# A change to a kernel

A Trainium2 kernel in raw Bass. Each change is traced through the code before it is run; then its result is given, and at the end why.

## The inputs

From the reference program:

~~~python
kernel_name = 'mk_metaformer_d1_conv_nhwc768_r4_41262d'
~~~

The reference program's inputs, by name, type and shape:

~~~text
x: float32 [4, 32, 32, 192]
L0_conv_Wq: float32 [192, 192]
L0_conv_bq: float32 [192]
L0_conv_Wk: float32 [192, 192]
L0_conv_bk: float32 [192]
L0_conv_Wv: float32 [192, 192]
L0_conv_bv: float32 [192]
L0_conv_Wp: float32 [192, 192]
L0_conv_bp: float32 [192]
L0_conv_rel_h: float32 [63, 16]
L0_conv_rel_w: float32 [63, 16]
L0_ffn_w1: float32 [768, 192]
L0_ffn_b1: float32 [768]
L0_ffn_alpha_w1: float32 [768]
L0_ffn_alpha_a1: float32 [192]
L0_ffn_w2: float32 [192, 768]
L0_ffn_b2: float32 [192]
L0_ffn_alpha_w2: float32 [192]
L0_ffn_alpha_a2: float32 [768]
~~~

## The kernel

This version passes the check below. Parts that the changes do not touch are left out, as marked.

~~~python
from contextlib import ExitStack
import concourse.bass as bass
from concourse import mybir
F32 = mybir.dt.float32
F16 = mybir.dt.float16
BF16 = mybir.dt.bfloat16
ALU = mybir.AluOpType
ACT = mybir.ActivationFunctionType
AX_X = mybir.AxisListType.X
P = 128
BATCH, GRID, C = 4, 32, 192
SEQ = GRID * GRID
TOKENS = BATCH * SEQ
NH = 12
HD = C // NH
QUAD = 4
NQUAD = NH // QUAD
QC = QUAD * HD
UNITS = BATCH * NQUAD
REL = 2 * GRID - 1
HALF = C // 2
GROUP = 512
TILES = GROUP // P
# ... lines 24 to 26 left out
KT = SEQ // P
SLOT = 32
PER = 8
CHUNKS = GRID // PER
BLK = GRID // 2
MAGIC = 1.5 * 2.0 ** 23
QN, QP = -8.0, 7.0
def need(eng, sem, value):
    if not isinstance(value, int) or value > 0:
        eng.wait_ge(sem, value)
class Group:
    def __init__(self, it, s):
        self.it, self.s, self.n = it, s, it * 2 + s
        self.first = isinstance(it, int) and self.n == 0
        self.last = isinstance(it, int) and self.n == GROUPS - 1
    def after(self, k):
        return Group(self.it + (self.s + k) // 2, (self.s + k) % 2)
# ... lines 44 to 47 left out
class Phase:
# ... lines 49 to 55 left out
    def sb(self, name, shape, dt):
        return self.stack.enter_context(self.nc.sbuf_tensor(f"{self.name}_{name}", shape, dt))
    def ps(self, name, shape, dt):
        return self.stack.enter_context(self.nc.psum_tensor(f"{self.name}_{name}", shape, dt))
    def sem(self, name):
        return self.stack.enter_context(self.nc.semaphore(f"{self.name}_{name}"))
    def block(self):
        return self.stack.enter_context(self.nc.Block())
def make_identity(pool, tile, cleared, done):
# ... lines 65 to 67 left out
    pool.affine_select(out=tile[:, :], in_=tile[:, :], compare_op=ALU.not_equal, fill=1.0, base=0,
                       pattern=[[-1, n]], channel_multiplier=1).then_inc(done, 1)
class Keep:
    def __init__(self, nc, stack, name):
        self.nc, self.stack, self.name = nc, stack, name
    sb, sem = Phase.sb, Phase.sem
class Operands(Keep):
    VARIANTS = 5
# ... lines 76 to 85 stand in the diff
        self.mix_q = [kept] + [self.sb(f"mix_q{i}", [P, self.VARIANTS, QUAD, SEQ], F16) for i in (1, 2)]
# ... lines 87 to 92 stand in the diff
        self.loaded = [self.sem(f"loaded{i}") for i in range(3)]
        early, late = (m[:, :, :, :].rearrange("p v j t -> p (v j t)") for m in self.mix_q[1:])
        tokens = BATCH * SEQ
        self.q_parts = [early[:, i * tokens:(i + 1) * tokens].rearrange("p (b t) -> p b t", b=BATCH) for i in range(NQUAD)]
        self.row_table = early[:, NQUAD * tokens:NQUAD * tokens + 2 * GRID * P]
        self.stage = [late[:, i * 2 * tokens:(i + 1) * 2 * tokens].rearrange("p (h b t) -> p h b t", h=2, b=BATCH) for i in range(2)]
        self.parts_area = late[:, 0:12 * GROUP]
        self.spare = late[:, 4 * tokens:].bitcast(F32)
        first = self.mix_q[0][:, :, :, :].bitcast(F32).rearrange("p v j t -> p (v j t)")
        self.full_area, first = first[:, 0:6 * GROUP], first[:, 6 * GROUP:]
        self.diff_area, self.weight_area = first[:, 0:CHUNKS * PER * P], first[:, CHUNKS * PER * P:]
        self.last_stored = self.sem("last_stored")
    def make_consts(self, pool, hot_a, hot_b, ones):
        consts, const_step, sum_pick = self.consts, self.const_step, self.sum_pick
        make_identity(pool, self.ident, const_step, consts)
        pool.memset(sum_pick[:, :], 0.0).then_inc(const_step, 1)
# ... lines 109 to 115 stand in the diff
        block = BLK * BLK
        marks = []
        for upper in (0, 2 * block):
            marks.append((hot_a, upper, block, cols))
            marks.append((hot_a, upper + block, block, rows))
            marks.append((hot_b, upper + block, block, cols))
        marks += [(hot_b, 2 * block, block, rows), (hot_b, 0, P, rows), (hot_b, P, P, rows)]
        for tile, at, n, pattern in marks:
# ... lines 124 to 133 stand in the diff
        for at, hot, n in rows:
            sp.dma_start(self.mix_k[0][at:at + n, :, :], hot[0:n, :].unsqueeze(1).to_broadcast([n, QUAD, SEQ])).then_inc(self.hot_out, 16)
    def copy_hot(self, sp):
# ... lines 137 to 142 stand in the diff
            src = self.qk_dram[bass.ds(image, 1), chunk, part, half * QC:(half + 1) * QC, :]
            return src.rearrange("b (d j) t -> (b d) (j t)", d=HD)
        for r, part in enumerate((0, 0, 1, 1)):
            src = q_or_k(0, part).unsqueeze(1).to_broadcast([HD, self.VARIANTS, QUAD * SEQ])
            sp.dma_start(self.mix_q[i][r * HD:(r + 1) * HD, :, :, :].rearrange("p v j t -> p v (j t)"), src).then_inc(self.loaded[i], 16)
        for r, part in enumerate((0, 1, 0, 1)):
            sp.dma_start(self.mix_k[i][r * HD:(r + 1) * HD, :, :].rearrange("p j t -> p (j t)"), q_or_k(1, part)).then_inc(self.loaded[i], 16)
        sp.dma_start(self.v_u[i][:, :, :, :].rearrange("p k h e -> p k (h e)"),
                     self.v_dram[bass.ds(image, 1), :, :, i * QUAD * SLOT:(i + 1) * QUAD * SLOT].rearrange("b p k e -> (b p) k e")).then_inc(self.loaded[i], 16)
    def load_bias(self, sp, u, i):
        ROW, COL = 0, 1
        a_parts = ((3, COL, 0), (0, ROW, 0), (1, COL, 0), (2, ROW, BLK))
        b_parts = ((3, ROW, 0), (4, ROW, BLK // 2), (0, COL, BLK), (1, ROW, BLK), (2, COL, BLK))
        for part in range(2):
            for at, n, fill in ((self.A_AT + part * BLK, BLK, a_parts), (self.B_AT + part * (BLK - 1), BLK - 1, b_parts)):
                for variant, t, first in fill:
                    src = self.bias_dram[bass.ds(u, 1), part, t, first * QUAD:(first + n) * QUAD, :]
                    src = src.rearrange("u (r j) q -> (u r) (j q)", j=QUAD)
                    if fill is a_parts and variant == 3:
                        sp.dma_start(self.mix_q[i][at:at + n, 3:5, :, :].rearrange("p v j t -> p v (j t)"),
                                     src.unsqueeze(1).to_broadcast([n, 2, QUAD * SEQ])).then_inc(self.loaded[i], 16)
                        continue
                    sp.dma_start(self.mix_q[i][at:at + n, variant, :, :].rearrange("p j t -> p (j t)"), src).then_inc(self.loaded[i], 16)
class FfnInputs(Keep):
    N_PARAMS = 3 + NH
    def __init__(self, nc, stack, area, x, wp, bp, b1, b2, att_dram):
        super().__init__(nc, stack, "fi")
        self.wp, self.bp, self.b1, self.b2, self.att_dram = wp, bp, b1, b2, att_dram
# ... lines 171 to 177 left out
        self.params_in, self.wp_zeroed = self.sem("params_in"), self.sem("wp_zeroed")
        self.x_loaded = [self.sem(f"x_loaded{s}") for s in range(2)]
        self.att_loaded = [self.sem(f"att_loaded{s}") for s in range(2)]
    def clear(self, pool):
        pool.memset(self.wp_sb[:, :, :], 0.0).then_inc(self.wp_zeroed, 1)
# ... lines 183 to 185 left out
    def load_wp(self, sp):
        sp.wait_ge(self.wp_zeroed, 1)
        for quad in range(NQUAD):
            for head in range(QUAD):
                r = (quad * QUAD + head) * HD
                sp.dma_start(self.wp_sb[head * SLOT:head * SLOT + HD, quad, :], self.wp[r:r + HD, :]).then_inc(self.params_in, 16)
    def load(self, sp, g):
        sp.dma_start(self.att[g.s][:, :, :], self.att_dram[bass.ds(g.n, 1), :, :, :].rearrange("n p g t -> (n p) g t")).then_inc(self.att_loaded[g.s], 16)
# ... lines 194 to 196 left out
class RelTables(Keep):
    def __init__(self, nc, stack, ops, rel_h, rel_w):
# ... lines 199 to 202 left out
        self.rel_made, self.diff_done, self.tab_hi, self.tab_lo = (self.sem(n) for n in ("rel_made", "diff_done", "tab_hi", "tab_lo"))
# ... lines 204 to 208 left out
        self.mask_step, self.rel_in, self.own_made = (self.sem(n) for n in ("mask_step", "rel_in", "own_made"))
    def make_mask(self, pool):
# ... lines 211 to 213 left out
        pool.affine_select(out=own2[:, :, :], in_=own2[:, :, :], compare_op=ALU.not_equal, fill=1.0, base=0,
                           pattern=[[-QUAD, P // QUAD], [-1, QUAD]], channel_multiplier=1).then_inc(mask_step, 1)
    def load(self, sp):
        for t, src in enumerate((self.rel_h, self.rel_w)):
            for part in range(2):
                sp.dma_start(self.rel_rows[t][part * QC:(part + 1) * QC, :], src.unsqueeze(1).to_broadcast([HD, QUAD, REL])).then_inc(self.rel_in, 16)
# ... lines 220 to 241 left out
    def make_high(self, act, c):
        act.wait_ge(self.diff_done, c + 1)
        act.activation(self.table_part(c, 0), self.diff[c % CHUNKS][:, :, :], ACT.Copy).then_inc(self.tab_hi, 1)
# ... lines 245 to 247 left out
def phase_project(nc, x, wq, bq, wk, bk, wv, bv, tables, ops, prepare, qk_dram, v_dram):
    with Phase(nc, "pr") as ph:
        ident = ph.sb("ident", [P, P], F32)
# ... lines 251 to 270 left out
        weights_in = ph.sem("weights_in")
        zeroed, ident_made, consts_made, pool_consts = (ph.sem(n) for n in ("zeroed", "ident_made", "consts_made", "pool_consts"))
        x_loaded = [ph.sem(f"x_loaded{s}") for s in range(2)]
        stored = [ph.sem(f"stored{s}") for s in range(2)]
        stats_done, aggr_done, eps_done, pow_done = (ph.sem(n) for n in ("stats_done", "aggr_done", "eps_done", "pow_done"))
        newton, xn_done, xt_ready, t_done = (ph.sem(n) for n in ("newton", "xn_done", "xt_ready", "t_done"))
        qk_done, v_done, f32_done, hi_done, lo_done, v_out = (
            ph.sem(n) for n in ("qk_done", "v_done", "f32_done", "hi_done", "lo_done", "v_out"))
# ... lines 279 to 343 left out
        def _(dve):
            def normalise(g):
# ... lines 346 to 357 left out
                dve.tensor_tensor(r1, r0, r0, ALU.mult).then_inc(newton, 1)
                dve.wait_ge(newton, g.n * 3 + 1)
                dve.scalar_tensor_tensor(out=r2, in0=r1, scalar=-0.5, in1=var_eps[g.s][:, :], op0=ALU.mult, op1=ALU.mult).then_inc(newton, 1)
                dve.wait_ge(newton, g.n * 3 + 2)
                dve.scalar_tensor_tensor(out=r1, in0=r2, scalar=1.5, in1=r0, op0=ALU.add, op1=ALU.mult).then_inc(newton, 1)
# ... lines 363 to 369 left out
            dve.memset(s_qk[:, 1:2], HD ** -0.5).then_inc(consts_made, 1)
            dve.memset(s_qk[QC:P, 2:3], HD ** -0.5).then_inc(consts_made, 1)
# ... lines 372 to 379 left out
            def emit(g):
# ... lines 381 to 383 left out
                for c in range(3):
                    dve.wait_ge(qk_done, g.n * 3 + c + 1)
                    dve.tensor_scalar(full[g.s][:, c, :], qk_ps[c][:, :], b_qk[:, c:c + 1], s_qk[:, c:c + 1], ALU.add, ALU.mult).then_inc(f32_done, 1)
# ... lines 387 to 397 left out
        def _(act):
            def take_turned(g):
                act.wait_ge(t_done, g.n + 1)
                need(act, v_done, g.n - 1)
                act.activation(x_t[g.s][:, :, :], t_ps[0:HALF, :, :], ACT.Copy).then_inc(xt_ready, 1)
            take_turned(FIRST)
            def emit(g):
                need(act, stored[g.s], g.it * (16 * per_group))
                for c in range(3):
                    act.wait_ge(f32_done, g.n * 3 + c + 1)
                    act.activation(parts[g.s][:, c, 0, :], full[g.s][:, c, :], ACT.Copy).then_inc(hi_done, 1)
# ... lines 409 to 415 left out
        def _(pe):
            def turn(g):
                pe.wait_ge(xn_done, g.n + 1)
                need(pe, xt_ready, g.n)
                for t in range(TILES):
                    for h in range(2):
                        last = pe.transpose(t_ps[0:HALF, h, t * P:(t + 1) * P], x_n[g.s][:, t, h * HALF:(h + 1) * HALF], ident[:, :])
                last.then_inc(t_done, 1)
            pe.wait_ge(ident_made, 1)
# ... lines 425 to 441 left out
def phase_rel_bias(nc, tables, bias_dram, ops, prepare):
    RING = 3
    TURN_AFTER = 4
    with Phase(nc, "rb") as ph:
        q_parts = ops.q_parts
        hot_a, hot_b, ones = ph.sb("hot_a", [BLK, SEQ], F16), ph.sb("hot_b", [BLK, SEQ], F16), ph.sb("ones", [2, SEQ], F16)
        stage = ops.stage
        b_ps = [ph.ps(f"b_ps{i}", [P, PER, BATCH, GRID], F32) for i in range(RING)]
        mm_done, hi_done, lo_done = (ph.sem(n) for n in ("mm_done", "hi_done", "lo_done"))
        stored = [ph.sem("stored0"), ops.last_stored]
        prep = prepare(ph)
        block = ph.block()
        work = [(quad, t) for quad in range(NQUAD) for t in range(2)]
        chunks = CHUNKS
        @block.gpsimd
# ... lines 457 to 462 stand in the diff
                if i == 3:
                    sp.wait_ge(stored[0], 64)
                    sp.wait_ge(stored[1], 32)
                    ops.load_bias(sp, 0, 0)
                sp.wait_ge(hi_done, (i + 1) * chunks)
                sp.wait_ge(lo_done, (i + 1) * chunks)
                for part in range(2):
                    dst = bias_dram.rearrange("(b g) h t r q -> g h t r b q", g=NQUAD)[quad, part, t]
# ... lines 471 to 473 left out
                if i == 2:
                    sp.wait_ge(prep.quantised, 1)
                    ops.load_qkv(sp, 0, 0)
            sp.wait_ge(ops.hot_out, 16 * ops.N_HOT)
            sp.wait_ge(stored[0], 32 * NQUAD)
# ... lines 479 to 496 left out
        def spots(i, t, ch):
            half, first = divmod(ch * PER, BLK)
# ... lines 499 to 521 left out
        def _(dve):
            for i, (quad, t) in enumerate(work):
# ... lines 524 to 529 left out
                    for value, hi, lo in spots(i, t, ch):
                        last = dve.tensor_tensor(lo, value, hi, ALU.subtract)
                    last.then_inc(lo_done, 1)
                if i == 1:
                    prep.scales(dve)
                    prep.quantise(dve, 0)
                if i == 3:
                    prep.quantise(dve, 1)
# ... lines 538 to 544 stand in the diff
    PIECES = QUAD * KT * 2
    PER_STEP = PIECES // STEPS
# ... lines 547 to 559 stand in the diff
        inv_wide = [o[:, :].rearrange("p (a r) -> p a r", r=SLOT) for o in o_n]
# ... lines 561 to 572 stand in the diff
        block = ph.block()
        class Unit:
            def __init__(self, u, image, static):
                self.u, self.image, self.buf = u, image, static % 3
                self.quad = static % NQUAD
                self.turn = image
                self.first, self.last = isinstance(u, int) and u == 0, isinstance(u, int) and u == UNITS - 1
            def after(self, k):
                static = self.buf + k
                return Unit(self.u + k, self.image + static // 3, static)
        BEFORE_FIRST = Unit(-1, -1, -1)
        def each_unit(eng, emit):
            for u in range(UNITS):
                emit(Unit(u, u // NQUAD, u))
# ... lines 587 to 599 stand in the diff
                bank_of[use] = free.pop(0)
# ... lines 601 to 614 stand in the diff
                    if n == SUMS_AT[k]:
                        take("half", 1 - k)
                    if n == SPREAD_AT[k]:
                        free.append(bank_of["half", 1 - k])
        assign(1)
        assign(0)
        def r_bank(*use):
            return r_ps[bank_of[use]]
        def wait_bank(pe, unit, *use):
# ... lines 624 to 651 stand in the diff
            def load(unit):
                ops.load_qkv(sp, unit.image, unit.buf)
                ops.load_bias(sp, unit.u, unit.buf)
            def store(unit, half):
                sp.wait_ge(norm_done, unit.u * 2 + half + 1)
                dst = out_dram[bass.ds(unit.image * 2 + half, 1), :, unit.quad, :].rearrange("n p t -> (n p) t")
                sp.dma_start(dst, o_n[half][:, :]).then_inc(o_stored[half], 16)
            ops.copy_hot(sp)
            ops.load_qkv(sp, 0, 1)
            sp.wait_ge(ops.last_stored, 32 * NQUAD)
            ops.load_bias(sp, 1, 1)
            ffn_in.load_wp(sp)
            def emit(unit):
                if not unit.first:
# ... lines 666 to 671 left out
            sp.wait_ge(o_stored[0], 16 * UNITS)
            sp.wait_ge(o_stored[1], 16 * (UNITS - 1))
            ffn_in.load_biases(sp)
            ffn_in.load(sp, FIRST)
            ffn_in.load(sp, FIRST.after(1))
            store(Unit(UNITS - 1, BATCH - 1, UNITS - 1), 1)
            for half in range(2):
                sp.wait_ge(o_stored[half], 16 * UNITS)
        @block.tensor
        def _(pe):
            def piece(unit, at):
                owner, i = (unit, at) if at < PIECES else (unit.after(1), at - PIECES)
                j, kh = i // (2 * TILES) % QUAD, i % 2
                qt = i // (PIECES // 2) * TILES + i // 2 % TILES
                wait_bank(pe, unit, "piece", at)
# ... lines 687 to 700 stand in the diff
                step = unit.u * STEPS + n
                if j % 2 == 0:
                    need(pe, exp_done, step * 2 + pair - 1)
                keys, queries = slice(kt * P, (kt + 1) * P), slice(half * GROUP, (half + 1) * GROUP)
                last = pe.matmul(s_ps[pair][:, j % 2, :], mix_k[unit.buf][:, j, keys], mix_q[unit.buf][:, ops.VARIANT_OF[kt], j, queries],
                                 start=True, stop=True)
                if j % 2 == 1:
                    last.then_inc(scores_done, 1)
            def weigh(unit, n):
                half, at = divmod(n, KT)
                kt = TILE_ORDER[at]
                step = unit.u * STEPS + n
                pe.wait_ge(exp_done, step * 2 + 2)
                if at == 0:
                    need(pe, o_out, unit.u * 2 + half)
                for j in range(QUAD):
                    last = pe.matmul(o_ps[j * SLOT:(j + 1) * SLOT, :], v_u[unit.buf][:, kt, j, :], probs[n % PRING][:, j, :],
                                     start=(at == 0), stop=(at == KT - 1), tile_position=(0, j * SLOT))
                last.then_inc(pv_done, 1)
            def sums(unit, half):
                pe.wait_ge(o_out, unit.u * 2 + half + 1)
                need(pe, norm_done, unit.u * 2 + half)
                if not (unit.last and half == 1):
                    wait_bank(pe, unit.after(half), "half", half)
                for t in range(TILES):
                    last = pe.matmul(r_bank("half", half)[:, t * QUAD:(t + 1) * QUAD], o_sb[half][:, t * P:(t + 1) * P], sum_pick[:, :], start=True, stop=True)
                last.then_inc(sums_done, 1)
            def spread(unit, half):
                pe.wait_ge(wide_done, unit.u * 2 + half + 1)
                for t in range(TILES):
# ... lines 731 to 769 stand in the diff
                        if owner and n == SUMS_AT[1 - half]:
                            sums(owner, half)
                        if owner and n == SPREAD_AT[1 - half]:
                            spread(owner, half)
            each_unit(pe, emit)
            last = Unit(UNITS - 1, BATCH - 1, UNITS - 1)
            for n in range(STEPS - LAG, STEPS):
                weigh(last, n)
            sums(last, 1)
            spread(last, 1)
        @block.scalar
        def _(act):
            def exps(unit, n):
                step = unit.u * STEPS + n
                need(act, pv_done, step - PRING + 1)
# ... lines 785 to 790 stand in the diff
                act.activation(o_sb[half][:, :], o_ps[:, :], ACT.Copy).then_inc(o_out, 1)
            def emit(unit):
                for n in range(STEPS):
                    exps(unit, n)
                    if n == O_AT[0] and not unit.first:
# ... lines 796 to 801 stand in the diff
        def _(dve):
            def reduce_piece(unit, at):
# ... lines 804 to 824 stand in the diff
                dve.reciprocal(inv[:, :], r_bank("half", half)[:, 0:TILES * QUAD]).then_inc(inv_done, 1)
                dve.wait_ge(inv_done, unit.u * 2 + half + 1)
                need(dve, o_stored[half], unit.u * 16)
                dve.tensor_copy(inv_wide[half][:, :, :], inv[:, :].unsqueeze(2).to_broadcast([P, TILES * QUAD, SLOT])).then_inc(wide_done, 1)
            def normalise(unit, half):
# ... lines 830 to 851 stand in the diff
                    for half, owner in ((1, None if unit.first else unit.after(-1)), (0, unit)):
                        if owner and n == SUMS_AT[1 - half]:
                            invert(owner, half)
                        if owner and n == SPREAD_AT[1 - half]:
                            normalise(owner, half)
            each_unit(dve, emit)
            last = Unit(UNITS - 1, BATCH - 1, UNITS - 1)
            invert(last, 1)
            normalise(last, 1)
class Weights(Keep):
    def __init__(self, nc, stack, w1, aw1, aa1, w2, aw2, aw2_cols, aa2):
# ... lines 863 to 868 left out
        self.step = self.sb("step", [P, 6], F32)
        self.bound = self.sb("bound", [P, 4], F32)
        self.inv_a1, self.inv_a2 = self.step[:, 4:5], self.step[:, 5:6]
        self.zeroed, self.ident_made, self.params_in, self.chained, self.turned, self.copied, self.quantised = (
            self.sem(n) for n in ("zeroed", "ident_made", "params_in", "chained", "turned", "copied", "quantised"))
# ... lines 874 to 889 left out
        self.ident = ph.sb("ident", [P, P], BF16)
# ... lines 891 to 904 left out
    def scales(self, dve):
        step, link = self.step, lambda ins: self.chain(dve, ins)
# ... lines 907 to 916 left out
        for at, edge, limit, op in ((0, 10.0, QP, ALU.min), (1, -10.0, QN, ALU.max)):
            link(dve.tensor_scalar(self.bound[:, at:at + 1], self.inv_a2, edge, MAGIC, ALU.mult, ALU.add))
            link(dve.tensor_scalar(self.bound[:, 2 + at:3 + at], self.bound[:, at:at + 1], MAGIC + limit, None, op))
    def quantise(self, dve, which):
# ... lines 921 to 925 left out
        dve.tensor_scalar(out, raw, -MAGIC, None, ALU.add).then_inc(self.quantised, 1)
    def turn(self, pe, which):
        pe.wait_ge(self.quantised, which + 1)
        if which == 0:
            pe.wait_ge(self.ident_made, 1)
            for h in range(2):
                for t in range(HT):
                    last = pe.transpose(self.w_ps[0:HALF, h, t * P:(t + 1) * P], self.w1_q[:, t, h * HALF:(h + 1) * HALF], self.ident[:, :])
        else:
            pe.wait_ge(self.copied, 1)
            for t in range(HT):
                for h in range(2):
                    last = pe.transpose(self.w_ps[:, t // 3, t % 3 * 256 + h * HALF:t % 3 * 256 + (h + 1) * HALF],
                                        self.w2_q[:, h, t * P:(t + 1) * P], self.ident[0:HALF, 0:HALF])
        last.then_inc(self.turned, 1)
    def finish(self, dve, which):
        dve.wait_ge(self.turned, which + 1)
# ... lines 943 to 948 left out
def phase_ffn(nc, ffn_in, wt, out):
    with Phase(nc, "ff") as ph:
        wp_sb, bp_row, b2_row, b1_sb, x_in, att = ffn_in.wp_sb, ffn_in.bp_row, ffn_in.b2_row, ffn_in.b1_sb, ffn_in.x_in, ffn_in.att
        params_in, x_loaded, att_loaded, N_PARAMS = ffn_in.params_in, ffn_in.x_loaded, ffn_in.att_loaded, ffn_in.N_PARAMS
        ident = ph.sb("ident", [P, P], BF16)
# ... lines 954 to 975 left out
        zeroed, ident_made, pool_consts, magic_made = (ph.sem(n) for n in ("zeroed", "ident_made", "pool_consts", "magic_made"))
        stored = [ph.sem(f"stored{s}") for s in range(2)]
        xb_done, proj_done, y_done, yb_done, stats_done, aggr_done, eps_done, pow_done, newton = (
            ph.sem(n) for n in ("xb_done", "proj_done", "y_done", "yb_done", "stats_done", "aggr_done", "eps_done", "pow_done", "newton"))
        yn_done, yr_done, yi_done, yq_done, t_done, yt_ready = (
            ph.sem(n) for n in ("yn_done", "yr_done", "yi_done", "yq_done", "t_done", "yt_ready"))
        h_done, gelu_done, round_done, bound_done, hq_done = (
            ph.sem(n) for n in ("h_done", "gelu_done", "round_done", "bound_done", "hq_done"))
        f_done, scaled, res_done = (ph.sem(n) for n in ("f_done", "scaled", "res_done"))
# ... lines 985 to 1047 left out
        def _(dve):
# ... lines 1049 to 1063 left out
            def normalise(g):
# ... lines 1065 to 1067 left out
                dve.tensor_tensor(r1, r0, r0, ALU.mult).then_inc(newton, 1)
                dve.wait_ge(newton, g.n * 3 + 1)
                dve.scalar_tensor_tensor(out=r2, in0=r1, scalar=-0.5, in1=var_eps[g.s][:, :], op0=ALU.mult, op1=ALU.mult).then_inc(newton, 1)
                dve.wait_ge(newton, g.n * 3 + 2)
                dve.scalar_tensor_tensor(out=r1, in0=r2, scalar=1.5, in1=r0, op0=ALU.add, op1=ALU.mult).then_inc(newton, 1)
# ... lines 1073 to 1077 left out
                dve.tensor_scalar(y_r[:, :, :], y_n[:, :, :], wt.inv_a1, MAGIC, ALU.mult, ALU.add).then_inc(yr_done, 1)
# ... lines 1079 to 1113 left out
        def _(act):
            act.wait_ge(magic_made, 1)
            act.wait_ge(params_in, 16 * N_PARAMS)
            def emit(g):
                act.wait_ge(t_done, g.n + 1)
                need(act, h_done, (g.n - 1) * HT)
                act.activation(y_t[g.s][:, :, :], t_ps[0:HALF, :, :], ACT.Copy).then_inc(yt_ready, 1)
# ... lines 1121 to 1131 left out
        def _(pe):
# ... lines 1133 to 1160 left out
            pe.wait_ge(ident_made, 1)
# ... lines 1162 to 1164 left out
            def emit(g):
                hidden(g)
                if not (g.last or g.after(1).last):
                    project(g.after(2))
                if not g.first:
                    second(g.after(-1))
            each_group(pe, emit)
            second(LAST)
def build(nc, a, out):
# ... lines 1174 to 1180 stand in the diff
        mix_q0 = kept.enter_context(nc.sbuf_tensor("op_mix_q0", [P, Operands.VARIANTS, QUAD, SEQ], F16))
        ffn_in = FfnInputs(nc, kept, mix_q0, a["x"], a["Wp"], a["bp"], a["b1"], a["b2"], att_dram)
        with ExitStack() as attending:
            ops = Operands(nc, attending, mix_q0, qk_dram, v_dram, bias_dram)
            weights.place(ops)
            with ExitStack() as relating:
# ... lines 1187 to 1193 stand in the diff
    import concourse.bacc as _bacc
    from concourse import mybir as _mybir
    from concourse.bass_utils import run_bass_kernel_spmd as _run
    nc = _bacc.Bacc("TRN2", target_bir_lowering=False, num_devices=1)
    arrays, args = {}, {}
    for name, value in inputs.items():
        value = _np.asarray(value)
        short = name.replace("L0_conv_", "").replace("L0_ffn_", "")
        if short == "x":
            value = value.reshape(BATCH, 2, BLK, 2, BLK, C).transpose(0, 1, 3, 2, 4, 5).reshape(TOKENS, C)
        if short in ("Wq", "Wk", "bq", "bk"):
            value = value.reshape(-1, NQUAD, QUAD, HD).swapaxes(2, 3).reshape(value.shape)
# ... lines 1206 to 1212 left out
        for key, array in laid.items():
            array = _np.ascontiguousarray(array)
            arrays[f"in_{key}"] = array
            args[key] = nc.dram_tensor(f"in_{key}", array.shape, _mybir.dt.from_np(array.dtype), kind="ExternalInput").ap()
# ... lines 1217 to 1220 left out
~~~

## The check

Each version is built for the chip and then run in the instruction-level simulator with its race detector on. The run must end, and the outputs must be finite and agree with the reference within bounds. A version can fail by a data race, a semaphore race, a deadlock, NaN or inf, wrong values, a read of memory that it has not written, or a refusal by the build. The simulator fills memory that was never written with NaN and refuses most reads of bytes that still belong to an earlier tile. The race detector takes semaphore waits and drains, with what follows from them, as order. Queue order serves between TensorE's matmuls and transposes, except in the row-tile case below; on another engine it does not order a compute instruction's write after an earlier compute instruction's read, whatever the distance. It also counts as data races, when nothing orders them, two engines on one PSUM bank and 32-partition quadrant, reads included; two matmuls from different row tiles of one tiling mode into one bank and quadrant; and two Pool instructions in which different Q7 cores both read or both write the same 16 partitions, the cores being counted from each operand's start partition. A wait on an engine's compute instruction covers its earlier compute instructions. Most reads of SBUF or PSUM bytes last written under another tensor's name are refused, padding included.

## Change 1, to the kernel above

~~~diff
--- before.py
+++ after.py
@@ -76,10 +76,10 @@
     TILE_ORDER = (2, 3, 4, 5, 6, 7, 0, 1)
     VARIANT_OF = (3, 4, 0, 0, 1, 1, 2, 2)
     SEGMENTS = ((3, 0, P), (4, P, P), (0, 2 * P, 2 * P), (1, 4 * P, 2 * P), (2, 6 * P, 2 * P))
-    A_AT, B_AT, MAX_ROW = 4 * HD, 4 * HD + 2 * BLK, 4 * HD + 2 * BLK + 2 * (BLK - 1)
+    A_AT, MAX_ROW, B_AT = 4 * HD, 4 * HD + 2 * BLK, 4 * HD + 2 * BLK + 2
     N_LOADS = 4 + 4 + 1 + 2 * (4 + 5)
     N_HOT = 5
-    assert MAX_ROW == P - 2
+    assert MAX_ROW % SLOT == 0 and B_AT + 2 * (BLK - 1) == P
     def __init__(self, nc, stack, kept, qk_dram, v_dram, bias_dram):
         super().__init__(nc, stack, "op")
         self.qk_dram, self.v_dram, self.bias_dram = qk_dram, v_dram, bias_dram
@@ -87,6 +87,8 @@
         self.mix_k = [self.sb(f"mix_k{i}", [P, QUAD, SEQ], F16) for i in range(3)]
         self.v_u = [self.sb(f"v_u{i}", [P, KT, QUAD, SLOT], F32) for i in range(3)]
         self.ident = self.sb("ident", [P, P], F32)
+        self.ident16 = self.sb("ident16", [P, P], F16)
+        self.max_zeroed = self.sem("max_zeroed")
         self.sum_pick = self.sb("sum_pick", [P, QUAD], F32)
         self.consts, self.const_step, self.hot_out = self.sem("consts"), self.sem("const_step"), self.sem("hot_out")
         self.hot_copied = self.sem("hot_copied")
@@ -109,7 +111,10 @@
         pool.memset(hot_a[:, :], 0.0).then_inc(const_step, 1)
         pool.memset(hot_b[:, :], 0.0).then_inc(const_step, 1)
         pool.memset(ones[:, :], 1.0).then_inc(const_step, 1)
-        pool.wait_ge(const_step, 5)
+        pool.memset(self.ident16[:, :], 0.0).then_inc(const_step, 1)
+        pool.wait_ge(const_step, 6)
+        pool.affine_select(out=self.ident16[:, :], in_=self.ident16[:, :], compare_op=ALU.not_equal, fill=1.0, base=0,
+                           pattern=[[-1, P]], channel_multiplier=1).then_inc(consts, 1)
         pool.affine_select(out=sum_pick[:, :], in_=sum_pick[:, :], compare_op=ALU.not_equal, fill=1.0, base=-HD,
                            pattern=[[-SLOT, QUAD]], channel_multiplier=1).then_inc(consts, 1)
         rows, cols = [[-1, BLK], [0, BLK]], [[0, BLK], [-1, BLK]]
@@ -124,10 +129,10 @@
             keys = tile[:, at:at + n].rearrange("p (r c) -> p r c", c=BLK)
             pool.affine_select(out=keys, in_=keys, compare_op=ALU.not_equal, fill=1.0, base=0,
                                pattern=[[pattern[0][0], n // BLK], pattern[1]], channel_multiplier=1).then_inc(const_step, 1)
-        pool.wait_ge(const_step, 5 + len(marks))
+        pool.wait_ge(const_step, 6 + len(marks))
         pool.nop().then_inc(consts, 1)
     def load_hot(self, sp, hot_a, hot_b, ones):
-        sp.wait_ge(self.consts, 3)
+        sp.wait_ge(self.consts, 4)
         rows = [(self.MAX_ROW, ones, 2)]
         for part in range(2):
             rows += [(self.A_AT + part * BLK, hot_a, BLK), (self.B_AT + part * (BLK - 1), hot_b, BLK - 1)]
@@ -137,6 +142,9 @@
         sp.wait_ge(self.hot_out, 16 * self.N_HOT)
         for i in (1, 2):
             sp.dma_start(self.mix_k[i][self.A_AT:P, :, :], self.mix_k[0][self.A_AT:P, :, :]).then_inc(self.hot_copied, 16)
+    def zero_max(self, pool, i):
+        rows = self.mix_q[i][self.MAX_ROW:self.B_AT, :, :, :].bitcast(F32).rearrange("p v j t -> p (v j t)")
+        pool.memset(rows, 0.0).then_inc(self.max_zeroed, 1)
     def load_qkv(self, sp, image, i):
         def q_or_k(which, part):
             chunk, half = ((which, i), (2, which))[i == 2]
@@ -457,6 +465,9 @@
         def _(pool):
             ops.make_consts(pool, hot_a, hot_b, ones)
             prep.pool(pool)
+            pool.wait_ge(prep.ident_made, 1)
+            pool.wait_ge(prep.quantised, 1)
+            ops.zero_max(pool, 0)
         @block.sync
         def _(sp):
             for i, (quad, t) in enumerate(work):
@@ -538,7 +549,7 @@
                 if i == TURN_AFTER:
                     prep.finish(dve, 0)
             prep.finish(dve, 1)
-def phase_attention(nc, ops, ffn_in, max_dram, out_dram):
+def phase_attention(nc, ops, ffn_in, out_dram):
     STEPS = 2 * KT
     LAG = 2
     PRING = 4
@@ -547,13 +558,13 @@
     LEAD = 3
     RING = 3
     with Phase(nc, "at") as ph:
-        mix_q, mix_k, v_u, ident, sum_pick = ops.mix_q, ops.mix_k, ops.v_u, ops.ident, ops.sum_pick
+        mix_q, mix_k, v_u, ident, ident16, sum_pick = ops.mix_q, ops.mix_k, ops.v_u, ops.ident, ops.ident16, ops.sum_pick
         MAX_ROW, TILE_ORDER = ops.MAX_ROW, ops.TILE_ORDER
         consts, loaded, N_LOADS = ops.consts, ops.loaded, ops.N_LOADS
         probs = [ph.sb(f"probs{i}", [P, QUAD, GROUP], F32) for i in range(PRING)]
         piece_max = [ph.sb(f"piece_max{h}", [P, PIECES // 2], F32) for h in range(2)]
         row_max = [ph.sb(f"row_max{h}", [P, QUAD * TILES], F32) for h in range(2)]
-        neg_max = [ph.sb(f"neg_max{h}", [QUAD * TILES, 2, P], F16) for h in range(2)]
+        neg_max = [ph.sb(f"neg_max{h}", [P, QUAD * TILES, 2], F16) for h in range(2)]
         o_sb = [ph.sb(f"o_sb{i}", [P, GROUP], F32) for i in range(2)]
         inv = ph.sb("inv", [P, TILES * QUAD], F32)
         o_n = [ph.sb(f"o_n{i}", [P, GROUP], F32) for i in range(2)]
@@ -561,12 +572,10 @@
         s_ps = [ph.ps(f"s_ps{i}", [P, 2, GROUP], F32) for i in range(2)]
         r_ps = [ph.ps(f"r_ps{i}", [P, GROUP], F32) for i in range(RING)]
         o_ps = ph.ps("o_ps", [P, GROUP], F32)
-        max_loaded = [ph.sem(f"max_loaded{h}") for h in range(2)]
-        max_spread = [ph.sem(f"max_spread{h}") for h in range(2)]
-        neg_out = [ph.sem(f"neg_out{h}") for h in range(2)]
+        max_rowed, max_in, max_spread = (ph.sem(n) for n in ("max_rowed", "max_in", "max_spread"))
         scores_done, exp_done, pv_done = (ph.sem(n) for n in ("scores_done", "exp_done", "pv_done"))
         piece_done, reduced = ph.sem("piece_done"), ph.sem("reduced")
-        max_done, max_turned, neg_hi, neg_done = (ph.sem(n) for n in ("max_done", "max_turned", "neg_hi", "neg_done"))
+        max_done, neg_hi, neg_done = (ph.sem(n) for n in ("max_done", "neg_hi", "neg_done"))
         o_out, sums_done, inv_done, wide_done, spread_done, norm_done = (
             ph.sem(n) for n in ("o_out", "sums_done", "inv_done", "wide_done", "spread_done", "norm_done"))
         o_stored = [ph.sem(f"o_stored{i}") for i in range(2)]
@@ -587,13 +596,17 @@
         def pieces(n):
             at = PIECES // 2 + (LEAD + n) * PER_STEP
             return list(range(at, at + PER_STEP))
-        TURN_AT = {1: STEPS // 2 - LEAD, 0: STEPS - LEAD}
+        TURN_AT = {}
+        for half in range(2):
+            for pair in range(2):
+                TURN_AT[half, pair] = ((1 - half) * KT + (pair + 1) * (KT // 2) - LEAD) % STEPS
         O_AT = (LAG - 1, KT + LAG - 1)
         SUMS_AT = (O_AT[0] + 1, O_AT[1] + 1)
         SPREAD_AT = (SUMS_AT[0] + 1, SUMS_AT[1] + 1)
-        TURN_J = 1
         BEFORE, AFTER = (0, 1, 1, 2, 2), 3
         bank_of, before_of, had = {}, {}, {}
+        def turned_at(n):
+            return [key for key, step in TURN_AT.items() if step == n]
         def assign(lag):
             free = list(range(RING))
             def take(*use):
@@ -601,14 +614,14 @@
                 before_of[use] = had.get(bank_of[use])
                 had[bank_of[use]] = (use, lag)
             for n in range(STEPS):
-                for at in pieces(n)[:BEFORE[TURN_J + 1]]:
+                for at in pieces(n)[:AFTER]:
                     take("piece", at)
                     free.append(bank_of["piece", at])
-                for half, step in TURN_AT.items():
-                    if n == step:
-                        take("maxima", half)
-                        free.append(bank_of["maxima", half])
-                for at in pieces(n)[BEFORE[TURN_J + 1]:]:
+                for half, pair in turned_at(n):
+                    for j in (2 * pair, 2 * pair + 1):
+                        take("maxima", half * QUAD + j)
+                        free.append(bank_of["maxima", half * QUAD + j])
+                for at in pieces(n)[AFTER:]:
                     take("piece", at)
                     free.append(bank_of["piece", at])
                 for k in range(2):
@@ -624,28 +637,38 @@
             (kind, i), lag = before_of[use]
             if kind == "piece" and not (unit.last and lag == 0 and i >= PIECES):
                 need(pe, reduced, (unit.u - lag) * PIECES + i + 1)
-            if kind == "piece" and unit.last and lag == 0 and i >= PIECES:
-                pe.wait_ge(neg_done, unit.u * 2 + 2)
             if kind == "half":
                 need(pe, norm_done, (unit.u - lag) * 2 + 1 - i)
-            if kind == "maxima":
-                need(pe, neg_done, (unit.u - lag) * 2 + (2 if i == 1 else 3))
+            if kind == "maxima" and not (unit.last and lag == 0 and i < QUAD):
+                need(pe, max_in, rows_in(unit.u - lag if i >= QUAD else unit.u - lag + 1, i))
+            if unit.last and lag == 0 and (kind == "piece" and i >= PIECES or kind == "maxima" and i < QUAD):
+                pe.wait_ge(reduced, UNITS * PIECES)
+                pe.wait_ge(max_in, rows_in(unit.u, QUAD + 1 if use[0] == "maxima" else 2 * QUAD - 1))
+        def rows_in(u, i):
+            return u * 2 * QUAD + i + 1
         @block.gpsimd
         def _(pool):
-            def exchange_max(unit, half):
-                pool.wait_ge(neg_done, unit.u * 2 + half + 1)
-                pool.dma_start(max_dram[half].rearrange("h r p -> r h p"), neg_max[half][:, :, :]).then_inc(neg_out[half], 16)
-                pool.wait_ge(neg_out[half], (unit.u + 1) * 16)
-                for variant in range(ops.VARIANTS):
-                    pool.dma_start(mix_q[unit.buf][MAX_ROW:P, variant, :, half * GROUP:(half + 1) * GROUP],
-                                   max_dram[half].rearrange("h (j t) p -> h j (t p)", j=QUAD)
-                                   ).then_inc((max_spread if variant else max_loaded)[half], 16)
+            def spread_max(unit, half, pair):
+                heads, cols = slice(2 * pair, 2 * pair + 2), slice(half * GROUP, (half + 1) * GROUP)
+                rows = mix_q[unit.buf][MAX_ROW:MAX_ROW + 2, :, heads, cols]
+                pool.wait_ge(max_in, rows_in(unit.u, half * QUAD + 2 * pair + 1))
+                pool.tensor_copy(rows[:, 1:, :, :], rows[:, 0:1, :, :].to_broadcast([2, ops.VARIANTS - 1, 2, GROUP])).then_inc(max_spread, 1)
             ffn_in.clear(pool)
-            exchange_max(Unit(0, 0, 0), 0)
+            pool.wait_ge(ffn_in.wp_zeroed, 1)
+            ops.zero_max(pool, 1)
+            for pair in range(2):
+                spread_max(Unit(0, 0, 0), 0, pair)
             def emit(unit):
-                exchange_max(unit, 1)
+                spread_max(unit, 1, 0)
+                if unit.first:
+                    pool.wait_ge(ops.last_stored, 32 * NQUAD)
+                if unit.u + 2 < UNITS:
+                    need(pool, pv_done, unit.u * STEPS)
+                    ops.zero_max(pool, unit.after(2).buf)
+                spread_max(unit, 1, 1)
                 if not unit.last:
-                    exchange_max(unit.after(1), 0)
+                    for pair in range(2):
+                        spread_max(unit.after(1), 0, pair)
             each_unit(pool, emit)
         @block.sync
         def _(sp):
@@ -687,14 +710,19 @@
                 for variant, first, n in ops.SEGMENTS:
                     if first // GROUP == kh:
                         last = pe.matmul(r_bank("piece", at)[:, first % GROUP:first % GROUP + n],
-                                         mix_q[owner.buf][0:MAX_ROW, variant, j, qt * P:(qt + 1) * P],
-                                         mix_k[owner.buf][0:MAX_ROW, j, first:first + n], start=True, stop=True)
+                                         mix_q[owner.buf][:, variant, j, qt * P:(qt + 1) * P],
+                                         mix_k[owner.buf][:, j, first:first + n], start=True, stop=True)
                 last.then_inc(piece_done, 1)
-            def turn(unit, half):
+            def turn(unit, half, pair):
                 owner = unit if half == 1 else unit.after(1)
-                pe.wait_ge(max_done, owner.u * 2 + half + 1)
-                wait_bank(pe, unit, "maxima", half)
-                pe.transpose(r_bank("maxima", half)[0:QUAD * TILES, 0:P], row_max[half][:, :], ident[:, :]).then_inc(max_turned, 1)
+                pe.wait_ge(neg_done, (owner.u * 2 + half) * 2 + pair + 1)
+                for j in (2 * pair, 2 * pair + 1):
+                    use = ("maxima", half * QUAD + j)
+                    wait_bank(pe, unit, *use)
+                    for t in range(TILES):
+                        last = pe.matmul(r_bank(*use)[MAX_ROW:MAX_ROW + 2, t * P:(t + 1) * P], neg_max[half][:, j * TILES + t, :], ident16[:, :],
+                                         start=True, stop=True, tile_position=(0, MAX_ROW))
+                    last.then_inc(max_rowed, 1)
             def scores(unit, n, j):
                 half, kt = n // KT, TILE_ORDER[n % KT]
                 pair = j // 2
@@ -731,39 +759,42 @@
                     last = pe.transpose(r_bank("half", half)[:, t * P:(t + 1) * P],
                                         inv_wide[half][:, t * QUAD:(t + 1) * QUAD, :].rearrange("p h r -> p (h r)"), ident[:, :])
                 last.then_inc(spread_done, 1)
-            pe.wait_ge(consts, 3)
+            pe.wait_ge(consts, 4)
+            pe.wait_ge(ops.max_zeroed, 1)
             pe.wait_ge(ops.hot_out, 16 * ops.N_HOT)
             pe.wait_ge(loaded[0], 16 * N_LOADS)
             for at in [at for n in range(STEPS) for at in pieces(n)]:
                 if at >= PIECES:
                     piece(BEFORE_FIRST, at)
-                if at == PIECES + PIECES // 2 + BEFORE[TURN_J + 1] - 1:
-                    turn(BEFORE_FIRST, 0)
+                for pair in range(2):
+                    if at == PIECES + (pair + 1) * (PIECES // 4) + AFTER - 1:
+                        turn(BEFORE_FIRST, 0, pair)
             def emit(unit):
                 nxt = unit.after(1)
                 for n in range(STEPS):
-                    if n % KT == 0:
-                        pe.wait_ge(max_loaded[n // KT], (unit.u + 1) * 16)
                     if n % KT == 2:
-                        pe.wait_ge(max_spread[n // KT], (unit.u + 1) * (16 * (ops.VARIANTS - 1)))
+                        pe.wait_ge(max_spread, unit.u * 4 + (n // KT + 1) * 2)
                     todo = [at for at in pieces(n) if at < PIECES or not unit.last]
                     if PIECES in todo and unit.first:
                         pe.wait_ge(ops.hot_copied, 32)
                     if PIECES in todo:
                         pe.wait_ge(loaded[nxt.buf], (nxt.turn + 1) * (16 * N_LOADS))
+                        pe.wait_ge(ops.max_zeroed, nxt.u + 1)
                     for j in range(QUAD):
                         for at in todo[BEFORE[j]:BEFORE[j + 1]]:
                             piece(unit, at)
+                        if n % KT == 0:
+                            pe.wait_ge(max_in, rows_in(unit.u, n // KT * QUAD + j))
                         scores(unit, n, j)
-                        for half, step in TURN_AT.items():
-                            if (n, j) == (step, TURN_J) and (half == 1 or not unit.last):
-                                turn(unit, half)
                     for at in todo[BEFORE[QUAD]:AFTER]:
                         piece(unit, at)
                     if n >= LAG:
                         weigh(unit, n - LAG)
                     elif not unit.first:
                         weigh(unit.after(-1), STEPS + n - LAG)
+                    for half, pair in turned_at(n):
+                        if half == 1 or not unit.last:
+                            turn(unit, half, pair)
                     for at in todo[AFTER:]:
                         piece(unit, at)
                     for half, owner in ((1, None if unit.first else unit.after(-1)), (0, unit)):
@@ -785,6 +816,12 @@
                 for pair in range(2):
                     act.wait_ge(scores_done, step * 2 + pair + 1)
                     act.activation(probs[n % PRING][:, 2 * pair:2 * pair + 2, :], s_ps[pair][:, :, :], ACT.Exp).then_inc(exp_done, 1)
+            def row_max_in(unit, half, pair):
+                owner = unit if half == 1 else unit.after(1)
+                for j in (2 * pair, 2 * pair + 1):
+                    act.wait_ge(max_rowed, rows_in(owner.u, half * QUAD + j))
+                    act.activation(mix_q[owner.buf][MAX_ROW:MAX_ROW + 2, 0, j, half * GROUP:(half + 1) * GROUP],
+                                   r_bank("maxima", half * QUAD + j)[MAX_ROW:MAX_ROW + 2, :], ACT.Copy).then_inc(max_in, 1)
             def take_out(unit, half):
                 act.wait_ge(pv_done, unit.u * STEPS + (half + 1) * KT)
                 need(act, norm_done, unit.u * 2 + half - 1)
@@ -796,6 +833,11 @@
                         take_out(unit.after(-1), 1)
                     if n == O_AT[1]:
                         take_out(unit, 0)
+                    for half, pair in turned_at(n):
+                        if half == 1 or not unit.last:
+                            row_max_in(unit, half, pair)
+            for pair in range(2):
+                row_max_in(BEFORE_FIRST, 0, pair)
             each_unit(act, emit)
             take_out(Unit(UNITS - 1, BATCH - 1, UNITS - 1), 1)
         @block.vector
@@ -804,21 +846,23 @@
                 half, i = at // (PIECES // 2) % 2, at % (PIECES // 2)
                 need(dve, piece_done, unit.u * PIECES + at + 1)
                 dve.tensor_reduce(piece_max[half][:, i:i + 1], r_bank("piece", at)[:, :], AX_X, ALU.max).then_inc(reduced, 1)
-            def join_max(unit, half):
+            def join_max(unit, half, pair):
                 owner = unit if half == 1 else unit.after(1)
-                dve.wait_ge(reduced, owner.u * PIECES + (half + 1) * (PIECES // 2))
-                need(dve, max_turned, owner.u * 2 + half - 1)
-                halves = piece_max[half][:, :].rearrange("p (r k) -> p r k", k=2)
-                dve.tensor_tensor(row_max[half][:, :], halves[:, :, 0], halves[:, :, 1], ALU.max).then_inc(max_done, 1)
-            def negate(unit, half):
+                dve.wait_ge(reduced, owner.u * PIECES + half * (PIECES // 2) + (pair + 1) * (PIECES // 4))
+                need(dve, neg_done, (owner.u * 2 + half) * 2 + pair - 3)
+                halves = piece_max[half][:, pair * (PIECES // 4):(pair + 1) * (PIECES // 4)].rearrange("p (r k) -> p r k", k=2)
+                dve.tensor_tensor(row_max[half][:, pair * 2 * TILES:(pair + 1) * 2 * TILES], halves[:, :, 0], halves[:, :, 1], ALU.max).then_inc(max_done, 1)
+            def negate_hi(unit, half, pair):
                 owner = unit if half == 1 else unit.after(1)
-                count = owner.u * 2 + half + 1
-                dve.wait_ge(max_turned, count)
-                need(dve, neg_out[half], owner.u * 16)
-                turned = r_bank("maxima", half)[0:QUAD * TILES, 0:P]
-                dve.tensor_scalar(neg_max[half][:, 0, :], turned, -1.0, None, ALU.mult).then_inc(neg_hi, 1)
+                rows, count = slice(pair * 2 * TILES, (pair + 1) * 2 * TILES), (owner.u * 2 + half) * 2 + pair + 1
+                dve.wait_ge(max_done, count)
+                need(dve, max_rowed, rows_in(owner.u - 1, half * QUAD + 2 * pair + 1))
+                dve.tensor_scalar(neg_max[half][:, rows, 0], row_max[half][:, rows], -1.0, None, ALU.mult).then_inc(neg_hi, 1)
+            def negate_lo(unit, half, pair):
+                owner = unit if half == 1 else unit.after(1)
+                rows, count = slice(pair * 2 * TILES, (pair + 1) * 2 * TILES), (owner.u * 2 + half) * 2 + pair + 1
                 dve.wait_ge(neg_hi, count)
-                dve.scalar_tensor_tensor(out=neg_max[half][:, 1, :], in0=turned, scalar=-1.0, in1=neg_max[half][:, 0, :],
+                dve.scalar_tensor_tensor(out=neg_max[half][:, rows, 1], in0=row_max[half][:, rows], scalar=-1.0, in1=neg_max[half][:, rows, 0],
                                          op0=ALU.mult, op1=ALU.subtract).then_inc(neg_done, 1)
             def invert(unit, half):
                 dve.wait_ge(sums_done, unit.u * 2 + half + 1)
@@ -830,22 +874,26 @@
                 dve.wait_ge(spread_done, unit.u * 2 + half + 1)
                 dve.tensor_tensor(o_n[half][:, :], o_sb[half][:, :], r_bank("half", half)[:, :], ALU.mult).then_inc(norm_done, 1)
             def step_pieces(unit, n):
-                turned = [half for half, step in TURN_AT.items() if n == step and (half == 1 or not unit.last)]
-                for half in turned:
-                    join_max(unit, half)
+                turned = [key for key in turned_at(n) if key[0] == 1 or not unit.last]
+                for key in turned:
+                    join_max(unit, *key)
                 for k, at in enumerate(pieces(n)):
                     if at < PIECES or not unit.last:
                         reduce_piece(unit, at)
-                    if k == BEFORE[TURN_J + 1]:
-                        for half in turned:
-                            negate(unit, half)
-            for at in [at for n in range(STEPS) for at in pieces(n)]:
-                if at == PIECES + PIECES // 2:
-                    join_max(BEFORE_FIRST, 0)
-                if at >= PIECES:
-                    reduce_piece(BEFORE_FIRST, at)
-                if at == PIECES + PIECES // 2 + BEFORE[TURN_J + 1]:
-                    negate(BEFORE_FIRST, 0)
+                    for key in turned:
+                        if k == 0:
+                            negate_hi(unit, *key)
+                        if k == 1:
+                            negate_lo(unit, *key)
+            for at in range(PIECES, pieces(STEPS - 1)[-1] + 1):
+                pair, past = divmod(at - PIECES, PIECES // 4)
+                if past == 0 and pair:
+                    join_max(BEFORE_FIRST, 0, pair - 1)
+                reduce_piece(BEFORE_FIRST, at)
+                if past == 0 and pair:
+                    negate_hi(BEFORE_FIRST, 0, pair - 1)
+                if past == 1 and pair:
+                    negate_lo(BEFORE_FIRST, 0, pair - 1)
             def emit(unit):
                 for n in range(STEPS):
                     step_pieces(unit, n)
@@ -1174,7 +1222,6 @@
     qk_dram = nc.dram_tensor("qk_parts", (BATCH, 3, 2, P, SEQ), F16).ap()
     v_dram = nc.dram_tensor("v_rows", (BATCH, P, KT, NH * SLOT), F32).ap()
     bias_dram = nc.dram_tensor("bias_parts", (UNITS, 2, 2, P, SEQ), F16).ap()
-    max_dram = nc.dram_tensor("max_rows", (2, 2, QUAD * TILES, P), F16).ap()
     att_dram = nc.dram_tensor("att", (GROUPS, P, NQUAD, GROUP), F32).ap()
     with ExitStack() as kept:
         weights = Weights(nc, kept, a["w1"], a["alpha_w1"], a["alpha_a1"], a["w2"], a["alpha_w2"], a["alpha_w2_cols"], a["alpha_a2"])
@@ -1187,7 +1234,7 @@
                 tables = RelTables(nc, relating, ops, a["rel_h"], a["rel_w"])
                 phase_project(nc, a["x"], a["Wq"], a["bq"], a["Wk"], a["bk"], a["Wv"], a["bv"], tables, ops, weights, qk_dram, v_dram)
                 phase_rel_bias(nc, tables, bias_dram, ops, weights)
-            phase_attention(nc, ops, ffn_in, max_dram, att_dram)
+            phase_attention(nc, ops, ffn_in, att_dram)
         phase_ffn(nc, ffn_in, weights, out)
 def kernel(**inputs):
     import numpy as _np
~~~

### Trace

1. Hunks in order.
- `Operands` constants: `MAX_ROW` becomes 64+32=96 and `B_AT` 98.
- New `ident16` [128,128] F16 and semaphore `max_zeroed`.
- `make_consts`: one more memset (`const_step`) and one more `affine_select` (`consts`); waits go 5→6 and 3→4.
- `zero_max`: memset of `mix_q[i][96:98]` as F32, called for buffer 0 in the bias phase.
- `phase_attention`: `max_dram` dropped, `neg_max` is [128,16,2], semaphores `max_rowed`, `max_in`, `max_spread`.
- `TURN_AT` per (half, pair), bank assignment, `wait_bank`.
- Pool: `spread_max` and `zero_max` replace DMAs.
- PE: pieces contract over 128 rows; `turn` is four matmuls per head into `r_ps` partitions 96:98.
- ACT: `row_max_in`. DVE: `join_max`, `negate_hi`, `negate_lo` per pair.
- Callers lose `max_dram`.

2. Row layout. A rows are 64..79 and 80..95, ones rows 96..97, B rows 98..112 and 113..127. The assert 98+30==128 holds. `load_hot` still writes five pieces, covering `mix_k` 64..127. `load_bias` leaves exactly rows 96 and 97 of `mix_q` unwritten, which `zero_max` fills.

3. Constants. `const_step` gets ident, sum_pick, hot_a, hot_b, ones, ident16 = 6, then nine marks. `consts` gets ident, ident16, sum_pick and the nop = 4. The nop follows a wait for the last mark, which covers earlier Pool work. `pe.wait_ge(consts, 4)` precedes the first use of `ident16`.

4. Does `zero_max(pool, 0)` overwrite live bytes? `mix_q[0]` holds `full_area`, `diff_area` and `weight_area`. The Pool waits `prep.quantised` 1, after DVE's first quantise. The SP overwrites partitions 0..63 of the same buffer with `load_qkv` after that wait too, though it has also waited on hi/lo counts. The users of `diff` appear through the project phase and, at i == 1, in the bias phase; some lines are left out. Buffer 1 (`q_parts`, `row_table`) is zeroed in the attention phase, after the bias block ends. Buffer 2 contains `stage`, and `pool.wait_ge(ops.last_stored, 32 * NQUAD)` stands before its zeroing.

5. Q7 cores. A start at partition 96 gives core 0 partitions that core 6 owns in a full-height instruction. Before the first such memset stand `wait_ge(prep.ident_made, 1)` and, in attention, `wait_ge(ffn_in.wp_zeroed, 1)`. After them the attention Pool instructions all start at 96 in both operands, so one core does them all. The crossing from `zero_max(0)` to `ffn_in.clear` rests on the end of the block; its barrier is not printed.

6. Piece arithmetic. PIECES=64, PER_STEP=4, `pieces(n)` starts at 44+4n. `TURN_AT`: (1,0)→1, (1,1)→5, (0,0)→9, (0,1)→13. Half 1 pair 0 needs pieces 32..47, ending in step 0; pair 1 needs 48..63, ending in step 4; next unit's pairs end with 79 (step 8) and 95 (step 12). Each join comes one step later with waits 64u+48, 64u+64 and so on. For the preamble, joins stand at 80 and 96 with waits 16 and 32, and turns follow pieces 82 and 98, matching the third-piece position in `assign`.

7. Banks, by hand. Step 1: 48→1, 49→2, 50→0, max4→1, max5→2, 51→0. Step 2: 52→1, 53→2, 54→0, 55→1, half1→2. Step 3: 56→0, 57→1, 58→0, 59→1. Step 4: 60→0, 61→1, 62→2, 63→0. Step 5: 64→1, 65→2, 66→0, max6→1, max7→2, 67→0. Steps 9 and 13 have the same pattern with max0..3. Step 10 gives half0→2. The free list ends as [0,1,2], so units repeat.
Piece 52 waits `max_in` 8u+5, ACT's read of max4. Piece 84 waits 8(u+1)+1, max0's read.

8. Skipped users. In the preamble, piece 68's recorded predecessor is max6, with a negative count, so no wait is made, while the real earlier reader of bank 1 is the reduce of 64. Is that a bank conflict? Piece 67 just before waits `reduced` 3 (for 66), which covers 64 and 65. It closes; 69 in bank 2 likewise. Piece 94 (recorded half0) is covered by 88's wait for 86, past 85.
In the last unit, max6 and max7 record unexecuted 64 and 65. They wait `reduced` 768 and `max_in` 8·11+6, which ACT supplies at step 1; no cycle. half0 records 85 and waits all eight `max_in`, covering max7's read in bank 2. The final `sums(last, 1)` has no bank wait, but PE has waited `norm_done` and all `max_in` by then.

9. Counts. `max_in` and `max_rowed` advance per head in the order half0 heads 0..3, half1 heads 0..3: `rows_in(u,i)`=8u+i+1. Scores at n=0 and 8 wait per head. `max_spread` is 2 after the Pool preamble, 4 after unit 0's half 1, 6 after the next half 0; PE waits 4u+2 and 4u+4. Steps 0 and 1 of a half use tiles 2 and 3, both variant 0, which ACT writes itself; the scores read variants 1..4 only after the `max_spread` wait.

10. Is zero guaranteed where pieces read? `max_zeroed` reaches 1 in the bias phase, 2 in the attention preamble, u+3 in `emit(u)`. PE waits nxt.u+1 before piece 64. ACT writes a (half, pair) column range only after PE's turn, behind `neg_done`, behind the reduces of all its pieces. Rezeroing waits `pv_done` 16u, so all scores of unit u−1, the previous owner, are finished; PE had itself waited on that unit's spreads, which orders Pool's old reads before Pool's new write.

11. DVE hazards. `negate_hi` waits `max_done`, `negate_lo` waits `neg_hi`. `join_max` waits `neg_done` idx−3, the previous unit's same pair. `negate_hi` waits `max_rowed` of the previous unit's second head of the pair, freeing `neg_max`. The `max_done` wait also orders the later overwrite of `piece_max`. In the last unit at step 5 the negates still run, since they stand outside the `if at` test.

12. Deadlock. At step 1 PE issues 48..50 and weighs the previous step 15, then turns. DVE reaches `negate_lo` after reducing 49, available. ACT has `exps(1)` and `take_out` ready, then `row_max_in`. PE's step 2 waits on that. Pool's zeroing for u+2 depends on `pv_done` 16u, issued at step 1; `spread_max(unit, 1, 1)` stands behind it on Pool and feeds PE's `max_spread` wait at step 10 of unit u, and PE's `max_zeroed` wait for it stands at step 5 of unit u+1. No cycle.

13. Legality. The turn matmul is lhsT [128,2] F16 by `ident16` F16 giving [2,128] fp32 at partition 96 with column tile 96. The Trainium skill's tensor engine page has the column tile follow the output's start partition, at 0/32/64/96. Four `start=True` writes use disjoint columns; the PSUM page says only bits are cleared, not data. out[m,n]=neg_max[n,m], the intended row. ACT reads PSUM 96:98 into SBUF 96:98; the Pool touches SBUF only. `ident16` adds 256 bytes during early phases; no total can be formed.

14. Weighing. No fault was found. The riskiest new access is the maxima bank reuse with skipped users, closed by piece 67's `reduced` wait and the last-unit branch of `wait_bank`. Residual risk is Q7 ownership at the phase change and hidden space. The forecast is a pass.

Verdict before the run: it passes the check (chance of passing: 77 in 100).

### Result

The version passed the check. It also gave the right result on a Trainium2 chip.

## Why change 1 passed

A near version failed with a data race:

~~~text
RaceCondition: Serialization hazard (Pool instruction with Q7 core 6 writing SBUF partitions 96-111 then Pool instruction with Q7 core 0 writing SBUF partitions 96-111): the earlier instruction is Pool instruction #103 and engine Pool is only synchronized with Pool instructions through #102 when the current instruction issues; two Q7 cores both reading, or both writing, the same 16 SBUF partitions at the same time can corrupt data and hang the Pool engine (seen on trn2 hardware). Make the Pool engine wait for the earlier instruction's completion before it issues the current one.
Earlier instruction:
[cut]
~~~

From that version to this one:

~~~diff
--- before.py
+++ after.py
@@ -466,4 +466,5 @@
             ops.make_consts(pool, hot_a, hot_b, ones)
             prep.pool(pool)
+            pool.wait_ge(prep.ident_made, 1)
             pool.wait_ge(prep.quantised, 1)
             ops.zero_max(pool, 0)
@@ -643,5 +644,5 @@
             if unit.last and lag == 0 and (kind == "piece" and i >= PIECES or kind == "maxima" and i < QUAD):
                 pe.wait_ge(reduced, UNITS * PIECES)
-                pe.wait_ge(max_in, rows_in(unit.u, 2 * QUAD - 1))
+                pe.wait_ge(max_in, rows_in(unit.u, QUAD + 1 if use[0] == "maxima" else 2 * QUAD - 1))
         def rows_in(u, i):
             return u * 2 * QUAD + i + 1
@@ -654,4 +655,5 @@
                 pool.tensor_copy(rows[:, 1:, :, :], rows[:, 0:1, :, :].to_broadcast([2, ops.VARIANTS - 1, 2, GROUP])).then_inc(max_spread, 1)
             ffn_in.clear(pool)
+            pool.wait_ge(ffn_in.wp_zeroed, 1)
             ops.zero_max(pool, 1)
             for pair in range(2):
~~~

The easiest break was a change of Q7 cores. `zero_max` starts at partition 96, so core 0 writes 96-111. A full-height Pool instruction from partition 0 gives those partitions to core 6. The rule comes from the message, and the Trainium skill's GPSIMD page agrees that consecutive Pool instructions are no barrier between cores.

Two waits hold it: `pool.wait_ge(prep.ident_made, 1)` before `ops.zero_max(pool, 0)`, and `pool.wait_ge(ffn_in.wp_zeroed, 1)` before `ops.zero_max(pool, 1)`. The near version lacked both and failed with core 6 writing, then core 0. The cut message does not name the instructions. #103 is likely the identity's `affine_select`, issued after a wait on its memset (#102); on that reading, `prep.quantised` alone did not cover it. The `ffn_in.clear` pair had the same gap (not run separately).

The other weak place is the last unit's bank wait. With `rows_in(unit.u, 2 * QUAD - 1)`, the write of max6 would wait for `max_in` 96, which needs max6 and max7 themselves: a cycle by the code, masked by the race (not run). `QUAD + 1` makes it 94, supplied by max5.

The trace in hindsight. Step 5 decided it: it named both waits that the near version lacked. Step 8 closed the bank waits; recounting gives 768 for `reduced`, 94 for max6 and max7, and 96 for half0, as traced. The slot sequence of step 7 also recounts, ending at [0,1,2].



Step 4 rested partly on left-out lines for the readers of `mix_q[0]`'s overlaid areas, and step 5 on an unprinted block barrier between `zero_max(0)` and `ffn_in.clear`. Step 13 formed no space total. The pass settles these for the check. The chip run showed the right result, which alone does not prove the absence of a race.

To carry over. When a Pool instruction starting at a nonzero partition is added, list the Pool instructions before it that also read, or also write, the same 16 partitions from another start, and find a wait, an explicit drain or a block's barrier that covers each one's completion. When a bank wait replaces a skipped user, check that the awaited count does not include the waiting instruction's own result.
